# A first full kernel for a macaron block: routed and shared feed-forward, causal attention, and a second routed and shared feed-forward, all in fp32

A Trainium2 kernel in Tile, reviewed for correctness before it was run.

## The reference

~~~python
import numpy as np
import jax
import jax.numpy as jnp
def _softmax(x, axis=-1):
    return jax.nn.softmax(x, axis=axis)
def _gelu(x):
    return jax.nn.gelu(x, approximate=True)
def _silu(x):
    return jax.nn.silu(x)
def _sigmoid(x):
    return jax.nn.sigmoid(x)
def _layernorm(x, axis=-1, eps=1e-05):
    m = jnp.mean(x, axis=axis, keepdims=True)
    v = jnp.var(x, axis=axis, keepdims=True)
    return (x - m) / jnp.sqrt(v + eps)
def _scatter_add(tgt, idx, src, axis=0):
    return tgt.at[idx].add(src)
def _segment_sum(src, seg, n):
    return jax.ops.segment_sum(src, seg, n)
kernel_name = 'mk_macaron_d1_jaxref_r8_2745a8'
def setup_inputs(seed: int=0):
    np.random.seed(seed)
    _w = jnp.asarray
    def _L0_attn_setup():
        import jax, jax.numpy as jnp
        import numpy as np
        import math
        HIDDEN = 256
        NUM_HEADS = 16
        HEAD_SIZE = HIDDEN // NUM_HEADS
        BATCH = 2
        SEQ = 256
        key = jax.random.key(seed)
        k_x, k_wq, k_bq, k_wo, k_bo = jax.random.split(key, 5)
        scale_in = 1.0 / math.sqrt(HIDDEN)
        return {'x': jax.random.normal(k_x, (BATCH, SEQ, HIDDEN), dtype=jnp.float32), 'Wqkv': jax.random.normal(k_wq, (HIDDEN, 3 * HIDDEN), dtype=jnp.float32) * scale_in, 'bqkv': jax.random.normal(k_bq, (3 * HIDDEN,), dtype=jnp.float32) * 0.01, 'Wo': jax.random.normal(k_wo, (HIDDEN, HIDDEN), dtype=jnp.float32) * scale_in, 'bo': jax.random.normal(k_bo, (HIDDEN,), dtype=jnp.float32) * 0.01}
    _L0_attn_in = _L0_attn_setup()
    def _L0_ffn_setup():
        import jax, jax.numpy as jnp
        import numpy as np
        HIDDEN = 256
        N_EXPERTS = 8
        N_SHARED = 2
        TOP_K = 2
        MOE_FF = 176
        SHARED_FF = N_SHARED * MOE_FF
        SCALE = 2.5
        BATCH, SEQ = (2, 128)
        key = jax.random.key(seed)
        ks = jax.random.split(key, 8)
        s = 0.02
        return {'hidden_states': jax.random.normal(ks[0], (BATCH, SEQ, HIDDEN), jnp.float32), 'gate_w': jax.random.normal(ks[1], (N_EXPERTS, HIDDEN), jnp.float32) * s, 'shared_wg': jax.random.normal(ks[2], (SHARED_FF, HIDDEN), jnp.float32) * s, 'shared_wu': jax.random.normal(ks[3], (SHARED_FF, HIDDEN), jnp.float32) * s, 'shared_wd': jax.random.normal(ks[4], (HIDDEN, SHARED_FF), jnp.float32) * s, 'exp_wg': jax.random.normal(ks[5], (N_EXPERTS, MOE_FF, HIDDEN), jnp.float32) * s, 'exp_wu': jax.random.normal(ks[6], (N_EXPERTS, MOE_FF, HIDDEN), jnp.float32) * s, 'exp_wd': jax.random.normal(ks[7], (N_EXPERTS, HIDDEN, MOE_FF), jnp.float32) * s}
    _L0_ffn_in = _L0_ffn_setup()
    _d = {'L0_attn_x': _L0_attn_in['x'], 'L0_attn_Wqkv': _L0_attn_in['Wqkv'], 'L0_attn_bqkv': _L0_attn_in['bqkv'], 'L0_attn_Wo': _L0_attn_in['Wo'], 'L0_attn_bo': _L0_attn_in['bo'], 'L0_ffn_gate_w': _L0_ffn_in['gate_w'], 'L0_ffn_shared_wg': _L0_ffn_in['shared_wg'], 'L0_ffn_shared_wu': _L0_ffn_in['shared_wu'], 'L0_ffn_shared_wd': _L0_ffn_in['shared_wd'], 'L0_ffn_exp_wg': _L0_ffn_in['exp_wg'], 'L0_ffn_exp_wu': _L0_ffn_in['exp_wu'], 'L0_ffn_exp_wd': _L0_ffn_in['exp_wd']}
    _x0 = _d['L0_attn_x']
    _d['L0_attn_x'] = jax.random.normal(jax.random.fold_in(jax.random.key(seed), 1), (4, 512, 256), dtype=_x0.dtype)
    del _x0
    return _d
def reference(L0_attn_x, L0_attn_Wqkv, L0_attn_bqkv, L0_attn_Wo, L0_attn_bo, L0_ffn_gate_w, L0_ffn_shared_wg, L0_ffn_shared_wu, L0_ffn_shared_wd, L0_ffn_exp_wg, L0_ffn_exp_wu, L0_ffn_exp_wd):
    def _L0_attn_ref(x, Wqkv, bqkv, Wo, bo):
        import jax, jax.numpy as jnp
        import numpy as np
        import math
        HIDDEN = 256
        NUM_HEADS = 16
        HEAD_SIZE = HIDDEN // NUM_HEADS
        BATCH = 2
        SEQ = 256
        b, s, _ = x.shape
        kqv = x @ Wqkv + bqkv
        kqv = kqv.reshape(b, s, 3, NUM_HEADS, HEAD_SIZE)
        q = kqv[:, :, 0]
        k = kqv[:, :, 1]
        v = kqv[:, :, 2]
        scores = jnp.einsum('bsnh,btnh->bnst', k, q) / math.sqrt(HEAD_SIZE)
        ones = jnp.ones_like(scores)
        scores = jnp.triu(scores) + -10000.0 * jnp.tril(ones, k=-1)
        attn = jax.nn.softmax(scores, axis=2)
        out = jnp.einsum('bnkq,bknh->bqnh', attn, v)
        out = out.reshape(b, s, NUM_HEADS * HEAD_SIZE)
        return out @ Wo + bo
    def _L0_ffn_ref(hidden_states, gate_w, shared_wg, shared_wu, shared_wd, exp_wg, exp_wu, exp_wd):
        import jax, jax.numpy as jnp
        import numpy as np
        HIDDEN = 256
        N_EXPERTS = 8
        N_SHARED = 2
        TOP_K = 2
        MOE_FF = 176
        SHARED_FF = N_SHARED * MOE_FF
        SCALE = 2.5
        BATCH, SEQ = (2, 128)
        B, S, D = hidden_states.shape
        T = B * S
        xf = hidden_states.reshape(T, D)
        scores = jax.nn.sigmoid(xf @ gate_w.T)
        topk_w, topk_idx = jax.lax.top_k(scores, TOP_K)
        topk_w = topk_w / (topk_w.sum(axis=-1, keepdims=True) + 1e-20)
        topk_w = topk_w * SCALE
        shared_out = jax.nn.silu(xf @ shared_wg.T) * (xf @ shared_wu.T) @ shared_wd.T
        h = jax.nn.silu(jnp.einsum('td,efd->etf', xf, exp_wg)) * jnp.einsum('td,efd->etf', xf, exp_wu)
        all_out = jnp.einsum('etf,edf->etd', h, exp_wd)
        picked = all_out[topk_idx, jnp.arange(T)[:, None]]
        routed_out = (topk_w[..., None] * picked).sum(axis=1)
        return (shared_out + routed_out).reshape(B, S, D)
    x = L0_attn_x
    x = x + 0.5 * _L0_ffn_ref(_layernorm(x, axis=-1), L0_ffn_gate_w, L0_ffn_shared_wg, L0_ffn_shared_wu, L0_ffn_shared_wd, L0_ffn_exp_wg, L0_ffn_exp_wu, L0_ffn_exp_wd)
    x = x + _L0_attn_ref(_layernorm(x, axis=-1), L0_attn_Wqkv, L0_attn_bqkv, L0_attn_Wo, L0_attn_bo)
    x = x + 0.5 * _L0_ffn_ref(_layernorm(x, axis=-1), L0_ffn_gate_w, L0_ffn_shared_wg, L0_ffn_shared_wu, L0_ffn_shared_wd, L0_ffn_exp_wg, L0_ffn_exp_wu, L0_ffn_exp_wd)
    return x
_drawn_inputs = setup_inputs
def setup_inputs(seed=0):
    import zlib
    import numpy as np
    out = dict(_drawn_inputs(seed))
    spreads = {}
    factors = {'L0_attn_bqkv': 4.878,
     'L0_attn_bo': 5.872,
     'L0_ffn_gate_w': 8.569,
     'L0_ffn_shared_wg': 2.893,
     'L0_ffn_shared_wu': 2.862,
     'L0_ffn_shared_wd': 2.857,
     'L0_ffn_exp_wg': 2.721,
     'L0_ffn_exp_wu': 2.692,
     'L0_ffn_exp_wd': 2.679}
    for name, (base, spread) in spreads.items():
        noise = np.random.default_rng([zlib.crc32(name.encode()), seed]).standard_normal(out[name].shape)
        drawn = base * np.exp(spread * noise) if base else spread * noise
        out[name] = jnp.asarray(drawn.astype(out[name].dtype))
    for name, factor in factors.items():
        out[name] = (out[name] * factor).astype(out[name].dtype)
    return out
~~~

## The kernel

A first version; none has passed the check yet.

The kernel keeps the four sequences in SBUF and runs both MoE layers sparsely. Normalised tokens are scattered by expert into a DRAM table, processed in 39 blocks of 128 rows with weights picked by register, and scattered back to be combined with their gates. Attention packs two heads into each 32-row strip, adds the softmax shift through a spare row of q and k, and overlaps the stages with a fixed PE order. Declared independence between the scatters keeps the many indirect DMAs from being serialised.

~~~python
from contextlib import ExitStack
import concourse.bass as bass
import concourse.tile as tile
from concourse import mybir
from concourse.masks import make_causal_mask, make_identity, make_lower_triangular
from concourse._compat import with_exitstack
F32 = mybir.dt.float32
I32 = mybir.dt.int32
U32 = mybir.dt.uint32
PE = mybir.EngineType.PE
SP = mybir.EngineType.SP
AF = mybir.ActivationFunctionType
ALU = mybir.AluOpType
AX = mybir.AxisListType
PSUM = bass.MemoryType.PSUM
DRAM = bass.MemoryType.DRAM
P = 128
B = 4
S = 512
D = 256
NT = S // P
KD = D // P
H = 16
HD = 16
NG = 4
NH = 2
E = 8
FE = 176
FS = 352
NC = 3
G2 = 2 * FE
FH = FE // 2
T = B * S
W = D + 16
ROWS = T + P
PADROW = E * ROWS
NB = T * 2 // P + E - 1
EPS = 1e-5
SCALE = 2.5
MASKED = -10000.0
DROP = -1e30
BIG = 3e38
def rows_of(c):
    return min(P, FS - c * P)
@with_exitstack
def macaron(ctx: ExitStack, tc: tile.TileContext, x_in, wqkv_in, bqkv_in, wo_in, bo_in, gate_in,
            swg_in, swu_in, swd_in, egu_in, ewd_in, out):
    nc = tc.nc
    const = ctx.enter_context(tc.tile_pool(name="const", bufs=1))
    work = ctx.enter_context(tc.tile_pool(name="work", bufs=2))
    dram = ctx.enter_context(tc.tile_pool(name="dram", bufs=1, space=DRAM))
    ps = ctx.enter_context(tc.tile_pool(name="ps", bufs=4, space=PSUM))
    def banks(name, shape=(P, 2, S)):
        return ps.tile(list(shape), F32, tag="ring", name=name, padded_shape=[P, 2, S])
    xs = [const.tile([P, NT, D], F32, name=f"x{b}") for b in range(B)]
    def load_x(b, eng):
        eng.dma_start(out=xs[b], in_=x_in[b].rearrange("(n p) d -> p n d", p=P))
    gw = const.tile([P, KD, E], F32, name="gw")
    wsg = const.tile([P, KD, FS], F32, name="wsg")
    wsu = const.tile([P, KD, FS], F32, name="wsu")
    wsd = const.tile([P, NC, D], F32, name="wsd")
    wgu = const.tile([P, KD, E * G2], F32, name="wgu")
    wd = const.tile([FH, 2, E * D], F32, name="wd")
    wqkv = const.tile([P, KD, 3 * D], F32, name="wqkv")
    wo = const.tile([P, KD, D], F32, name="wo")
    bv = const.tile([P, D], F32, name="bv")
    bo = const.tile([P, D], F32, name="bo")
    bqk = const.tile([P, 2, NH], F32, name="bqk")
    load_x(0, nc.sync)
    load_x(1, nc.scalar)
    nc.sync.dma_start(out=gw, in_=gate_in.rearrange("(k p) e -> p k e", p=P))
    nc.scalar.dma_start(out=wsg, in_=swg_in.rearrange("(k p) f -> p k f", p=P))
    nc.sync.dma_start(out=wsu, in_=swu_in.rearrange("(k p) f -> p k f", p=P))
    load_x(2, nc.sync)
    nc.sync.dma_start(out=wsd[:, 0:2, :], in_=swd_in[0:2 * P, :].rearrange("(c p) d -> p c d", p=P))
    nc.sync.dma_start(out=wsd[0:FS - 2 * P, 2, :], in_=swd_in[2 * P:FS, :])
    load_x(3, nc.sync)
    for lo in (0, E * G2 // 2):
        hi = lo + E * G2 // 2
        nc.sync.dma_start(out=wgu[:, :, lo:hi], in_=egu_in[:, lo:hi].rearrange("(k p) f -> p k f", p=P))
    nc.sync.dma_start(out=wd, in_=ewd_in.rearrange("(c p) n -> p c n", p=FH))
    ident = const.tile([P, P], F32, name="ident")
    make_identity(nc, ident)
    eps = const.tile([P, 1], F32, name="eps")
    nc.vector.memset(eps, EPS)
    desc = const.tile([P, NT, E], F32, name="desc")
    for e in range(E):
        nc.vector.memset(desc[:, :, e:e + 1], float(E - e))
    nc.gpsimd.dma_start(out=wqkv, in_=wqkv_in.rearrange("(k p) n -> p k n", p=P))
    nc.gpsimd.dma_start(out=wo, in_=wo_in.rearrange("(k p) n -> p k n", p=P))
    nc.gpsimd.dma_start(out=bv, in_=bqkv_in[2 * D:3 * D].partition_broadcast(P))
    nc.gpsimd.dma_start(out=bo, in_=bo_in.partition_broadcast(P))
    with nc.allow_non_contiguous_dma(reason="512 biases, once"):
        nc.gpsimd.dma_start(out=bqk, in_=bqkv_in[0:2 * D].rearrange("(s h p) -> p s h", s=2, h=NH))
    own = const.tile([P, 2], F32, name="own")
    extra = const.tile([P, 2], F32, name="extra")
    blocks = ident.rearrange("p (r c) -> p r c", c=32)
    for v in range(2):
        nc.vector.tensor_reduce(own[:, v:v + 1], blocks[:, :, 16 * v:16 * v + 16], AX.XY, ALU.add)
        at0 = 16 * (1 - v)
        nc.vector.tensor_reduce(extra[:, v:v + 1], blocks[:, :, at0:at0 + 1], AX.XY, ALU.add)
    qscale = const.tile([P, 2], F32, name="qscale")
    nc.vector.tensor_scalar(qscale, extra, -0.25, 0.25, ALU.mult, ALU.add)
    qbias = const.tile([P, 2, NH], F32, name="qbias")
    kbias = const.tile([P, 2, NH], F32, name="kbias")
    for v in range(2):
        nc.vector.tensor_scalar(qbias[:, v], bqk[:, 0], qscale[:, v:v + 1], None, ALU.mult)
        nc.vector.tensor_scalar(
            kbias[:, v], bqk[:, 1], own[:, v:v + 1], extra[:, v:v + 1], ALU.mult, ALU.add
        )
    causal = const.tile([P, P], F32, name="causal")
    make_causal_mask(nc, causal, mask_val=DROP)
    later = const.tile([P, P], F32, name="later")
    make_lower_triangular(nc, later, val=1.0, diag=False)
    ones = const.tile([P, P], F32, name="ones")
    nc.gpsimd.memset(ones, 1.0)
    nfloor = const.tile([P, NT], F32, name="nfloor")
    nc.gpsimd.memset(nfloor, -MASKED)
    nc.gpsimd.affine_select(
        out=nfloor, in_=nfloor, compare_op=ALU.not_equal, fill=BIG,
        base=-(S - 1), pattern=[[P, NT]], channel_multiplier=1,
    )
    def numbers(pool, name, pattern, base=0, channel=0):
        t = pool.tile([P] + [n for _, n in pattern], F32, name=name)
        nc.gpsimd.iota(t, pattern=pattern, base=base, channel_multiplier=channel,
                       allow_small_or_imprecise_dtypes=True)
        return t
    token = numbers(const, "token", [[P, B * NT]], channel=1)
    first_row = numbers(const, "first_row", [[0, NT], [ROWS, E]])
    blank = const.tile([P, W], F32, name="blank")
    nc.gpsimd.memset(blank, 0.0)
    nc.gpsimd.iota(blank[:, D:D + 1], pattern=[[0, 1]], base=T, channel_multiplier=1,
                   allow_small_or_imprecise_dtypes=True)
    nc.gpsimd.memset(blank[:, D + 1:D + 2], -1.0)
    dispatched, returned = {}, {}
    for layer in (0, 2):
        dispatched[layer] = dram.tile([PADROW + P, W], F32, name=f"dispatched{layer}")
        returned[layer] = dram.tile([2 * T + P, D], F32, name=f"returned{layer}")
        nc.gpsimd.dma_start(out=dispatched[layer][PADROW:PADROW + P, :], in_=blank)
    spread = []
    for v in range(2):
        t = const.tile([P, NT, 4, 32], F32, name=f"spread{v}")
        nc.gpsimd.memset(t, 0.0)
        spread.append(t)
    def norm(b, pool=None):
        x = xs[b]
        st = work.tile([P, NT, 6], F32, tag="st", name="st")
        mv = work.tile([P, NT, 2], F32, tag="mv", name="mv")
        for t in range(NT):
            nc.vector.bn_stats(st[:, t, :], x[:, t, :])
        for t in range(NT):
            nc.vector.bn_aggr(mv[:, t, :], st[:, t, :])
        sd = work.tile([P, NT], F32, tag="sd", name="sd")
        nc.scalar.activation(sd, mv[:, :, 1], AF.Sqrt, bias=eps)
        rs = work.tile([P, NT], F32, tag="rs", name="rs")
        nc.vector.reciprocal(rs, sd)
        xn = (pool or work).tile([P, NT, W], F32, tag="xn", name="xn", bufs=3 if pool else 1)
        for t in range(NT):
            nc.vector.tensor_scalar(
                xn[:, t, 0:D], x[:, t, :], mv[:, t, 0:1], rs[:, t:t + 1], ALU.subtract, ALU.mult
            )
        return xn
    def transposed(src, tag, bufs):
        dst = work.tile([P, KD, S], F32, tag=tag, name=tag, bufs=bufs)
        pt = banks("pt")
        for k in range(KD):
            for t in range(NT):
                nc.tensor.transpose(pt[:, k, t * P:(t + 1) * P], src[:, t, k * P:(k + 1) * P], ident)
            if k % 2 == 0:
                nc.vector.tensor_copy(dst[:, k, :], pt[:, k])
            else:
                nc.scalar.copy(dst[:, k, :], pt[:, k])
        return dst
    counts, gates = {}, {}
    def moved(layer, ins):
        tc.declare_no_dep(ins, group=f"moved{layer}", reason="distinct rows")
        tc.add_to_no_dep_group(f"moved{layer}", ins)
        moves[layer].append(ins)
    moves = {0: [], 2: []}
    backs = {0: [], 2: []}
    SYNC = mybir.DependencyInfo(mybir.DependencyClass.Sync, mybir.DependencyReason.DATA)
    def after(ins, others):
        for o in others:
            tc.add_manual_dep(ins, o.name, SYNC, reason="rows written through indices")
    def route(layer, b, xn, xnT):
        pl = banks("pl")[:, 0, 0:NT * E].rearrange("p (t e) -> p t e", e=E)
        for t in range(NT):
            for k in range(KD):
                nc.tensor.matmul(
                    pl[:, t, :], lhsT=xnT[:, k, t * P:(t + 1) * P], rhs=gw[:, k, :],
                    start=(k == 0), stop=(k == KD - 1),
                )
        def small(tag, shape=(P, NT, E)):
            return work.tile(list(shape), F32, tag=tag, name=tag)
        def over(v):
            return v.unsqueeze(2).to_broadcast([P, NT, E])
        sc = small("r_sc")
        nc.scalar.activation(sc, pl, AF.Sigmoid)
        best = small("r_best", (P, 2, NT))
        hot = small("r_hot", (P, 2, NT, E))
        def first_of_max(src, n, km):
            m = best[:, n]
            nc.vector.tensor_reduce(m, src, AX.X, ALU.max)
            eq = small(f"r_eq{n}")
            nc.vector.tensor_tensor(eq, src, over(m), ALU.is_equal)
            nc.vector.tensor_tensor(eq, eq, desc, ALU.mult)
            nc.vector.tensor_reduce(km, eq, AX.X, ALU.max)
            nc.vector.tensor_tensor(hot[:, n], eq, over(km), ALU.is_equal)
        nc.gpsimd.memset(xn[:, :, D + 2:W], 0.0)
        nc.gpsimd.tensor_copy(xn[:, :, D], token[:, NT * b:NT * (b + 1)])
        k1 = small("r_k1", (P, NT))
        first_of_max(sc, 0, k1)
        nc.gpsimd.tensor_copy(xn[:, :, D + 1], k1)
        rest = small("r_rest")
        nc.vector.scalar_tensor_tensor(rest, hot[:, 0], -4.0, sc, ALU.mult, ALU.add)
        first_of_max(rest, 1, small("r_k2", (P, NT)))
        both = small("r_both")
        nc.vector.tensor_tensor(both, hot[:, 0], hot[:, 1], ALU.add)
        if b == 0:
            counts[layer] = const.tile([P, B * NT + 1, E], F32, name=f"counts{layer}")
            nc.vector.memset(counts[layer][:, 0], 0.0)
        cum = counts[layer]
        for t in range(NT):
            n = b * NT + t
            nc.vector.tensor_tensor(cum[:, n + 1], cum[:, n], both[:, t], ALU.add)
        return xn, hot, both, best
    def place(layer, b, routed):
        xn, hot, both, best = routed
        cum = counts[layer][:, b * NT:(b + 1) * NT]
        pp = banks("pp")[:, 0, 0:NT * E]
        nc.tensor.matmul(pp, lhsT=later, rhs=both.rearrange("p t e -> p (t e)"), start=True, stop=False)
        nc.tensor.matmul(pp, lhsT=ones, rhs=cum.rearrange("p t e -> p (t e)"), start=False, stop=True)
        row = work.tile([P, NT, E], F32, tag="r_row", name="r_row")
        nc.vector.tensor_tensor(row, pp.rearrange("p (t e) -> p t e", e=E), first_row, ALU.add)
        sel = work.tile([P, 2, NT, E], F32, tag="r_sel", name="r_sel")
        nc.vector.tensor_tensor(sel, hot, row.unsqueeze(1).to_broadcast([P, 2, NT, E]), ALU.mult)
        dest = work.tile([P, 2, NT], F32, tag="r_dest", name="r_dest")
        nc.vector.tensor_reduce(dest, sel, AX.X, ALU.add)
        at = work.tile([P, 2, NT], U32, tag="r_at", name="r_at")
        nc.vector.tensor_copy(at, dest)
        for t in range(NT):
            for n in range(2):
                moved(layer, nc.gpsimd.indirect_dma_start(
                    out=dispatched[layer][:], out_offset=bass.IndirectOffsetOnAxis(ap=at[:, n, t:t + 1], axis=0),
                    in_=xn[:, t, :], in_offset=None,
                ).ins)
        den = work.tile([P, NT], F32, tag="r_den", name="r_den")
        nc.vector.scalar_tensor_tensor(den, best[:, 0], 1e-20, best[:, 1], ALU.add, ALU.add)
        rec = work.tile([P, NT], F32, tag="r_rec", name="r_rec")
        nc.vector.reciprocal(rec, den)
        gate = work.tile([P, 2, NT], F32, tag="gate", name="gate", bufs=B + 1)
        nc.vector.scalar_tensor_tensor(
            gate, best, 0.5 * SCALE, rec.unsqueeze(1).to_broadcast([P, 2, NT]), ALU.mult, ALU.mult
        )
        gates[layer, b] = gate
    def plan(fp, layer):
        total = banks("total")[:, 0, 0:E]
        nc.tensor.matmul(total, lhsT=ones, rhs=counts[layer][:, B * NT], start=True, stop=True)
        def small(name, shape, dt=F32):
            return fp.tile(list(shape), dt, tag=name, name=name)
        pads = small("p_pads", (P, E), I32)
        nc.vector.tensor_tensor(pads, total, first_row[:, 0], ALU.add)
        filled = numbers(fp, "filled", [[0, E], [P, T // P]])
        block = numbers(fp, "block", [[1, NB], [0, E]])
        block_row = numbers(fp, "block_row", [[P, NB]])
        one8 = small("one8", (P, E))
        nc.gpsimd.memset(one8, 1.0)
        more = small("p_more", (P, E, T // P))
        nc.vector.tensor_tensor(
            more, total.unsqueeze(2).to_broadcast([P, E, T // P]), filled, ALU.is_gt
        )
        need = small("p_need", (P, E))
        nc.vector.tensor_reduce(need, more, AX.X, ALU.add)
        end = small("p_end", (P, E))
        nc.vector.tensor_tensor_scan(end, one8, need, 0.0, ALU.mult, ALU.add)
        ends = end.unsqueeze(1).to_broadcast([P, NB, E])
        past = small("p_past", (P, NB, E))
        nc.vector.tensor_tensor(past, block, ends, ALU.is_ge)
        ex = small("p_ex", (P, NB))
        nc.vector.tensor_reduce(ex, past, AX.X, ALU.add)
        nc.vector.tensor_tensor(past, past, ends, ALU.mult)
        st = small("p_st", (P, NB))
        nc.vector.tensor_reduce(st, past, AX.X, ALU.max)
        row = small("p_row", (P, NB))
        nc.vector.scalar_tensor_tensor(row, st, -float(P), block_row, ALU.mult, ALU.add)
        nc.vector.scalar_tensor_tensor(row, ex, float(ROWS), row, ALU.mult, ALU.add)
        rows_i = small("p_rows", (P, NB), I32)
        nc.vector.tensor_scalar(rows_i, row, float(PADROW), None, ALU.min)
        gu_i = small("p_gu", (P, NB), I32)
        nc.vector.tensor_scalar(gu_i, ex, E - 1.0, float(G2), ALU.min, ALU.mult)
        d_i = small("p_d", (P, NB), I32)
        nc.vector.tensor_scalar(d_i, ex, E - 1.0, float(D), ALU.min, ALU.mult)
        number = small("p_number", (P, NB))
        nc.vector.tensor_scalar(number, ex, -1.0, float(E), ALU.mult, ALU.add)
        for e in range(E):
            r = value(pads[0:1, e:e + 1], SP, PADROW - P)
            moved(layer, nc.sync.dma_start(out=dispatched[layer][bass.ds(r, P), :], in_=blank).ins)
        return rows_i, gu_i, d_i, number
    def value(ap, engine, top):
        return nc.values_load(
            ap, engines=[engine], min_val=0, max_val=top,
            skip_runtime_bounds_check_because="the table is made from counts that add up to the tokens",
        )
    def experts(fp, layer, table):
        rows_i, gu_i, d_i, number = table
        pairs = [list(range(j, min(j + 2, NB))) for j in range(0, NB, 2)]
        xbs, ids, xTs, hbs, hTs = {}, {}, {}, {}, {}
        def load(p):
            xb = fp.tile([P, 2, W], F32, tag="xb", name="xb", bufs=5)
            n = len(pairs[p])
            for i, j in enumerate(pairs[p]):
                r = value(rows_i[0:1, j:j + 1], SP, PADROW)
                ins = nc.sync.dma_start(out=xb[:, i], in_=dispatched[layer][bass.ds(r, P), :]).ins
                after(ins, moves[layer])
            xbs[p] = xb
            second = fp.tile([P, 2], F32, tag="second", name="second", bufs=3)
            j = pairs[p][0]
            nc.vector.tensor_tensor(
                second[:, 0:n], xb[:, 0:n, D + 1], number[:, j:j + n], ALU.not_equal
            )
            to = fp.tile([P, 2], U32, tag="to", name="to", bufs=6)
            nc.vector.scalar_tensor_tensor(
                to[:, 0:n], second[:, 0:n], float(T), xb[:, 0:n, D], ALU.mult, ALU.add
            )
            ids[p] = to
        def turn_rows(p):
            xb, n = xbs.pop(p), len(pairs[p])
            pt = banks("xt")[:, 0].rearrange("p (i k q) -> p i k q", i=2, k=KD)
            for i in range(n):
                for k in range(KD):
                    nc.tensor.transpose(pt[:, i, k], xb[:, i, k * P:(k + 1) * P], ident)
            xT = fp.tile([P, 2, KD, P], F32, tag="xT", name="xT", bufs=2)
            nc.scalar.copy(xT[:, 0:n], pt[:, 0:n])
            xTs[p] = xT
        def gate_up(p):
            xT, n = xTs.pop(p), len(pairs[p])
            gu = banks("gu")
            for i, j in enumerate(pairs[p]):
                o = value(gu_i[0:1, j:j + 1], PE, (E - 1) * G2)
                for k in range(KD):
                    nc.tensor.matmul(
                        gu[:, i, 0:G2], lhsT=xT[:, i, k], rhs=wgu[:, k, bass.ds(o, G2)],
                        start=(k == 0), stop=(k == KD - 1),
                    )
            a = fp.tile([P, 2, FE], F32, tag="ab", name="ab", bufs=2)
            nc.scalar.activation(a[:, 0:n], gu[:, 0:n, 0:FE], AF.Silu)
            hb = fp.tile([P, 2, FE], F32, tag="hb", name="hb", bufs=2)
            nc.vector.tensor_tensor(hb[:, 0:n], a[:, 0:n], gu[:, 0:n, FE:G2], ALU.mult)
            hbs[p] = hb
        def turn_hidden(p):
            hb, n = hbs.pop(p), len(pairs[p])
            pt = banks("ht")[0:FH, 0].rearrange("p (i c q) -> p i c q", i=2, c=2)
            for i in range(n):
                for c in range(2):
                    nc.tensor.transpose(pt[:, i, c], hb[:, i, c * FH:(c + 1) * FH], ident)
            hT = fp.tile([FH, 2, 2, P], F32, tag="hT", name="hT", bufs=2)
            nc.vector.tensor_copy(hT[:, 0:n], pt[:, 0:n])
            hTs[p] = hT
        def down(p):
            hT, n, to = hTs.pop(p), len(pairs[p]), ids.pop(p)
            py = banks("yb")[:, 0].rearrange("p (i d) -> p i d", d=D)
            for i, j in enumerate(pairs[p]):
                o = value(d_i[0:1, j:j + 1], PE, (E - 1) * D)
                for c in range(2):
                    nc.tensor.matmul(
                        py[:, i], lhsT=hT[:, i, c], rhs=wd[:, c, bass.ds(o, D)],
                        start=(c == 0), stop=(c == 1),
                    )
            y = fp.tile([P, 2, D], F32, tag="yb", name="yb", bufs=3)
            nc.scalar.copy(y[:, 0:n], py[:, 0:n])
            for i in range(n):
                ins = nc.gpsimd.indirect_dma_start(
                    out=returned[layer][:], out_offset=bass.IndirectOffsetOnAxis(ap=to[:, i:i + 1], axis=0),
                    in_=y[:, i], in_offset=None,
                ).ins
                tc.declare_no_dep(ins, group=f"back{layer}", reason="distinct rows")
                tc.add_to_no_dep_group(f"back{layer}", ins)
                backs[layer].append(ins)
        AHEAD = 3
        N = len(pairs)
        for p in range(AHEAD):
            load(p)
        for s in range(N + 3):
            if s + AHEAD < N:
                load(s + AHEAD)
            for f, p in ((turn_rows, s), (gate_up, s - 1), (turn_hidden, s - 2), (down, s - 3)):
                if 0 <= p < N:
                    f(p)
    def combine(fp, layer, b, last):
        x, gate = xs[b], gates[layer, b]
        ys = fp.tile([P, 2, NT, D], F32, tag="ys", name="ys", bufs=2)
        for n in range(2):
            lo = n * T + b * S
            ins = nc.sync.dma_start(
                out=ys[:, n], in_=returned[layer][lo:lo + S, :].rearrange("(t p) d -> p t d", p=P)
            ).ins
            after(ins, backs[layer])
        for q in range(NT // 2):
            for t in (2 * q, 2 * q + 1):
                for n in range(2):
                    nc.vector.scalar_tensor_tensor(
                        x[:, t], ys[:, n, t], gate[:, n, t:t + 1], x[:, t], ALU.mult, ALU.add
                    )
            if last:
                nc.sync.dma_start(
                    out=out[b, 2 * q * P:(2 * q + 2) * P, :].rearrange("(n p) d -> p n d", p=P),
                    in_=x[:, 2 * q:2 * q + 2],
                )
    hs = {}
    def shared_up(b, xnT, c):
        m = rows_of(c)
        gu = banks("gs")
        for i, w in enumerate((wsg, wsu)):
            for k in range(KD):
                nc.tensor.matmul(
                    gu[:m, i, :], lhsT=w[:, k, c * P:c * P + m], rhs=xnT[:, k, :],
                    start=(k == 0), stop=(k == KD - 1),
                )
        a = work.tile([P, S], F32, tag="a", name="a", bufs=2)
        nc.scalar.activation(a[:m], gu[:m, 0, :], AF.Silu)
        h = work.tile([P, S], F32, tag="h", name="h", bufs=NC + 1)
        nc.vector.tensor_tensor(h[:m], a[:m], gu[:m, 1, :], ALU.mult)
        hs[b, c] = h
    def shared_down(b, q):
        po = banks("po")[:, 0].rearrange("p (i d) -> p i d", d=D)
        for i in range(2):
            t = 2 * q + i
            for c in range(NC):
                m = rows_of(c)
                nc.tensor.matmul(
                    po[:, i, :], lhsT=hs[b, c][:m, t * P:(t + 1) * P], rhs=wsd[:m, c, :],
                    start=(c == 0), stop=(c == NC - 1),
                )
        xv = xs[b][:, 2 * q:2 * q + 2, :]
        nc.vector.scalar_tensor_tensor(xv, po, 0.5, xv, ALU.mult, ALU.add)
    LEAD = 6
    TILES = [3, 2, 0, 1]
    def attention(ap, xnT_of, prepare, following):
        qs, ks, vas, mxs, nms, oTs, prs = {}, {}, {}, {}, {}, {}, {}
        def project(b, half):
            xnT = xnT_of[b]
            pq = banks("pq")
            for s in range(2):
                for k in range(KD):
                    c0 = s * D + half * P
                    nc.tensor.matmul(
                        pq[:, s], lhsT=wqkv[:, k, c0:c0 + P], rhs=xnT[:, k, :],
                        start=(k == 0), stop=(k == KD - 1),
                    )
            q = ap.tile([P, 2, S], F32, tag="qT", name="qT", bufs=3)
            kt = ap.tile([P, 2, S], F32, tag="kT", name="kT", bufs=3)
            for v in range(2):
                nc.vector.tensor_scalar(
                    q[:, v], pq[:, 0], qscale[:, v:v + 1], qbias[:, v, half:half + 1], ALU.mult, ALU.add
                )
                nc.scalar.activation(
                    kt[:, v], pq[:, 1], AF.Identity, bias=kbias[:, v, half:half + 1], scale=own[:, v:v + 1]
                )
            qs[b, half], ks[b, half] = q, kt
        def values(b, i):
            if i == 0:
                va = ap.tile([P, NT, H, 32], F32, tag="va", name="va", bufs=2)
                nc.gpsimd.memset(va, 0.0)
                nc.gpsimd.memset(va[:, :, :, 0:1], 1.0)
                vas[b] = va
                mxs[b] = ap.tile([P, NT, H], F32, tag="mx", name="mx", bufs=2)
                nms[b] = ap.tile([P, NT, H], F32, tag="nm", name="nm", bufs=2)
                x = xs[b]
                nc.gpsimd.tensor_tensor(x, x, bo.unsqueeze(1).to_broadcast([P, NT, D]), ALU.add)
            xnT, va = xnT_of[b], vas[b]
            pv = banks("pv")
            for n in range(2):
                t = 2 * i + n
                for k in range(KD):
                    nc.tensor.matmul(
                        pv[:, n, 0:D], lhsT=xnT[:, k, t * P:(t + 1) * P],
                        rhs=wqkv[:, k, 2 * D:3 * D], start=(k == 0), stop=(k == KD - 1),
                    )
                nc.vector.tensor_tensor(
                    va[:, t, :, 1:1 + HD], pv[:, n, 0:D].rearrange("p (h d) -> p h d", d=HD),
                    bv.rearrange("p (h d) -> p h d", d=HD), ALU.add,
                )
        def rows(r):
            return slice(32 * r, 32 * r + 32)
        def max_pair(w, pair):
            b, g, t = w // 16, w // 4 % 4, TILES[w % 4]
            half, v, n = g // 2, g % 2, (t + 1) * P
            sc = banks("sm")
            for i in range(2):
                r = rows(2 * pair + i)
                nc.tensor.matmul(
                    sc[:, i, :n], lhsT=qs[b, half][r, v, t * P:n], rhs=ks[b, half][r, v, 0:n],
                    start=True, stop=True,
                )
            dg = sc[:, :, t * P:n]
            nc.vector.tensor_tensor(dg, dg, causal.unsqueeze(1).to_broadcast([P, 2, P]), ALU.add)
            h = 4 * g + 2 * pair
            nc.vector.tensor_reduce(mxs[b][:, t, h:h + 2], sc[:, :, :n], AX.X, ALU.max)
        def spread_out(j):
            b, g = j // 4, j % 4
            hs = slice(4 * g, 4 * g + 4)
            nc.vector.scalar_tensor_tensor(
                nms[b][:, :, hs], mxs[b][:, :, hs], -1.0,
                nfloor.unsqueeze(2).to_broadcast([P, NT, 4]), ALU.mult, ALU.min,
            )
            nc.vector.tensor_copy(spread[g % 2][:, :, :, 16 * (1 - g % 2)], nms[b][:, :, hs])
        def shift(j):
            b, g = j // 4, j % 4
            q, sp = qs[b, g // 2], spread[g % 2]
            pm = banks("pm")[:, 0]
            for t in range(NT):
                nc.tensor.transpose(pm[:, t * P:(t + 1) * P], sp[:, t].rearrange("p r c -> p (r c)"), ident)
            nc.vector.tensor_tensor(q[:, g % 2], q[:, g % 2], pm, ALU.add)
        def exp_pair(w, pair):
            b, g, c = w // 16, w // 4 % 4, w % 4
            half, v, n = g // 2, g % 2, S - c * P
            if pair == 0:
                prs[w] = ap.tile([P, 4, n], F32, tag=f"pr{c}", name=f"pr{c}", bufs=2 if c < 2 else 1)
            pr = prs[w]
            sc = banks("se")
            for i in range(2):
                r = rows(2 * pair + i)
                nc.tensor.matmul(
                    sc[:, i, :n], lhsT=ks[b, half][r, v, c * P:(c + 1) * P], rhs=qs[b, half][r, v, c * P:S],
                    start=True, stop=True,
                )
            nc.scalar.activation(pr[:, 2 * pair:2 * pair + 2], sc[:, :, :n], AF.Exp)
            dg = pr[:, 2 * pair:2 * pair + 2, 0:P]
            nc.gpsimd.affine_select(
                out=dg, in_=dg, compare_op=ALU.is_ge, fill=0.0,
                base=0, pattern=[[0, 2], [1, P]], channel_multiplier=-1,
            )
        def weigh(j):
            b, g = j // 4, j % 4
            if g == 0:
                oTs[b] = ap.tile([P, NG, S], F32, tag="oT", name="oT")
            av = banks("av")[:, 0]
            for c in range(NT):
                pr = prs.pop(4 * j + c)
                for r in range(4):
                    nc.tensor.matmul(
                        av[rows(r), c * P:S], lhsT=vas[b][:, c, 4 * g + r, :], rhs=pr[:, r],
                        start=(c == 0), stop=(c == NT - 1),
                    )
            nc.scalar.copy(oTs[b][:, g, :], av)
        ats, aTs, wes = {}, {}, {}
        def masked_weight(b):
            we = ap.tile([P, NT, H], F32, tag="we", name="we", bufs=2)
            nc.vector.tensor_scalar(we, nms[b], -MASKED, MASKED, ALU.min, ALU.add)
            nc.scalar.activation(we, we, AF.Exp)
            wes[b] = we
            ats[b] = ap.tile([P, NT, D], F32, tag="at", name="at")
        def normalize(b, t):
            va, we, at = vas[b], wes[b], ats[b]
            both = banks("pw")
            pw = both[:, 0, 0:H * (1 + HD)].rearrange("p (h d) -> p h d", d=1 + HD)
            for c in range(t, NT):
                nc.tensor.matmul(
                    pw, lhsT=(later if c == t else ones), rhs=va[:, c, :, 0:1 + HD],
                    start=(c == t), stop=(c == NT - 1),
                )
            pa = both[:, 1]
            for g in range(NG):
                nc.tensor.transpose(pa[:, g * P:(g + 1) * P], oTs[b][:, g, t * P:(t + 1) * P], ident)
            o = ap.tile([P, H, 1 + HD], F32, tag="o", name="o", bufs=2)
            nc.vector.tensor_tensor(o, pw, we[:, t].unsqueeze(2).to_broadcast([P, H, 1 + HD]), ALU.mult)
            nc.vector.tensor_tensor(
                o, o, pa.rearrange("p (h d) -> p h d", d=32)[:, :, 0:1 + HD], ALU.add
            )
            rc = ap.tile([P, H], F32, tag="rc", name="rc", bufs=2)
            nc.vector.reciprocal(rc, o[:, :, 0])
            nc.vector.tensor_tensor(
                at[:, t].rearrange("p (h d) -> p h d", d=HD), o[:, :, 1:1 + HD],
                rc.unsqueeze(2).to_broadcast([P, H, HD]), ALU.mult,
            )
        def turn(b):
            aTs[b] = transposed(ats[b], "fT", 2)
        def output(b):
            aT, x = aTs[b], xs[b]
            py = banks("py").rearrange("p i (j d) -> p (i j) d", d=D)
            for t in range(NT):
                for k in range(KD):
                    nc.tensor.matmul(
                        py[:, t], lhsT=aT[:, k, t * P:(t + 1) * P], rhs=wo[:, k, :],
                        start=(k == 0), stop=(k == KD - 1),
                    )
            for i in range(2):
                xv = x[:, 2 * i:2 * i + 2]
                nc.vector.tensor_tensor(xv, xv, py[:, 2 * i:2 * i + 2], ALU.add)
        beside = {}
        def at_step(s, f, *args):
            beside.setdefault(s, []).append((f, args))
        NW = 16 * B
        for b in range(B):
            first = 16 * b - LEAD
            if b:
                for n, (f, args) in enumerate(
                    [(project, (b, 0)), (values, (b, 0)), (values, (b, 1)), (project, (b, 1))]
                ):
                    at_step(first - 6 + n, f, *args)
                for n in range(2):
                    at_step(first - 9 + n, prepare, b, n)
            for n in range(NT):
                at_step(16 * b + 18 + n, normalize, b, n)
            at_step(16 * b + 17, masked_weight, b)
            at_step(16 * b + 22, turn, b)
            at_step(16 * b + 24, output, b)
            for n in range(3 if b > 1 else 3 + NC + 2):
                at_step(16 * b + 26 + 2 * n, following, b, n)
        for j in range(4 * B):
            ready = 4 * j + 4 - LEAD
            at_step(ready, spread_out, j)
            at_step(4 * j - 1, shift, j)
            at_step(4 * j + 5, weigh, j)
        project(0, 0)
        values(0, 0)
        project(0, 1)
        values(0, 1)
        for s in range(-LEAD, 16 * B + 18):
            for f, args in beside.get(s, []):
                f(*args)
            w = s + LEAD
            for pair in range(2):
                if w < NW:
                    max_pair(w, pair)
                if 0 <= s < NW:
                    exp_pair(s, pair)
    rowsT, routed, normed, ready = {}, {}, {}, {}
    def take_in(layer, b, i, pool=None):
        if i == 0:
            normed[b] = norm(b, pool)
        elif i == 1:
            xn = normed.pop(b)
            rowsT[b] = transposed(xn, "fT", 2)
            routed[b] = route(layer, b, xn, rowsT[b])
        else:
            place(layer, b, routed.pop(b))
    def shared(b, i):
        if i < NC:
            shared_up(b, rowsT[b], i)
        else:
            shared_down(b, i - NC)
    def prepare(b, i):
        if i == 0:
            normed[b] = norm(b)
        else:
            ready[b] = transposed(normed.pop(b), "xnT", 2)
    def following(b, i):
        if i < 3:
            take_in(2, b, i)
        else:
            shared(b, i - 3)
    ALL = range(NC + 2)
    def run_shared(b, pieces=ALL):
        for i in pieces:
            shared(b, i)
    with tc.manual_schedule(engines={PE}):
        with tc.tile_pool(name="experts0", bufs=1) as fp:
            def take(b, i):
                take_in(0, b, i, fp)
            take(0, 0)
            take(0, 1)
            take(1, 0)
            take(1, 1)
            run_shared(0, range(0, 2))
            take(0, 2)
            run_shared(0, range(2, NC + 2))
            take(2, 0)
            take(2, 1)
            take(1, 2)
            run_shared(1)
            take(3, 0)
            take(3, 1)
            take(2, 2)
            run_shared(2, range(0, 2))
            take(3, 2)
            table = plan(fp, 0)
            run_shared(2, range(2, NC + 2))
            experts(fp, 0, table)
            for b in range(B):
                combine(fp, 0, b, False)
                if b == 0:
                    prepare(0, 0)
            run_shared(3)
            prepare(0, 1)
        with tc.tile_pool(name="attention", bufs=1) as ap:
            attention(ap, ready, prepare, following)
        with tc.tile_pool(name="experts2", bufs=1) as fp:
            table = plan(fp, 2)
            run_shared(2)
            experts(fp, 2, table)
            run_shared(3)
            for b in range(B):
                combine(fp, 2, b, True)
def kernel(**inputs):
    import numpy as np
    import concourse.bacc as bacc
    from concourse.bass_utils import run_bass_kernel_spmd
    a = {k.split("_", 1)[1]: np.asarray(v) for k, v in inputs.items()}
    heads = np.arange(D).reshape(NH, 4, 2, HD).transpose(0, 2, 1, 3).reshape(D)
    cols = np.concatenate([np.arange(2 * D), 2 * D + heads])
    given = {
        "x": a["attn_x"],
        "wqkv": a["attn_Wqkv"][:, cols],
        "bqkv": a["attn_bqkv"][cols],
        "wo": a["attn_Wo"][heads],
        "bo": a["attn_bo"],
        "gate": a["ffn_gate_w"].T,
        "swg": a["ffn_shared_wg"].T,
        "swu": a["ffn_shared_wu"].T,
        "swd": a["ffn_shared_wd"].T,
        "egu": np.concatenate([a["ffn_exp_wg"], a["ffn_exp_wu"]], axis=1).reshape(E * G2, D).T,
        "ewd": a["ffn_exp_wd"].transpose(2, 0, 1).reshape(FE, E * D),
    }
    nc = bacc.Bacc("TRN2", target_bir_lowering=False, num_devices=1)
    arrays, args = {}, []
    for name, v in given.items():
        v = np.ascontiguousarray(v)
        arrays[f"in_{name}"] = v
        args.append(nc.dram_tensor(f"in_{name}", v.shape, mybir.dt.from_np(v.dtype), kind="ExternalInput").ap())
    args.append(nc.dram_tensor("out", (B, S, D), F32, kind="ExternalOutput").ap())
    with tile.TileContext(nc) as tc:
        macaron(tc, *args)
    r = run_bass_kernel_spmd(nc, [arrays], core_ids=[0])
    return r.results[0]["out"]
~~~

## The check

The check is the build for the chip, then a run in the instruction-level simulator with its race detector on. The run must end, and the outputs must be finite and agree with the reference within bounds. The ways it can end:

A. it passes
B. a data race: two accesses to the same memory (SBUF, PSUM or DRAM) that nothing orders, a PSUM bank conflict among them
C. a semaphore race: a wait that different increments can meet, or an increment or clear that is not ordered with a wait and can change what the wait sees
D. deadlock or hang: instructions wait on each other for ever, whether the build finds the cycle, the simulator stops, or the run times out
E. NaN or inf turns up in an output or on the way
F. wrong values: finite, but they differ from the reference by more than the check allows
G. a read of memory that was never written or still holds another tile's data, or an access out of bounds
H. the build refuses the kernel: no space, an operand or instruction that the hardware rules do not allow, or a check of the builder such as low-precision accumulation
I. the chip stops the program with an error

## The review, before the run

**SBUF space.** `const` is about 83.0 KB, `work` about 36.4 KB and `attention` about 91.9 KB. That totals roughly 211.3 KB against about 212,800 usable bytes. It fits with 32-byte padding, but tightly.

**PSUM.** `ring` is 4 × 2 banks, which is all eight. Accumulation groups sharing a bank run one after another. In `weigh` the four interleaved groups sit in different quadrants, and the Trainium skill's PSUM page clears bits per bank and quadrant, so `start=(c == 0)` is sound. The K=32 pairs write separate banks.

**Slots against the fixed PE order.**
- `qT` has 3 buffers. `project(1,1)` at step 7 precedes `exp_pair(7)`, the last reader of (0,0). Only the evacuation waits, and three ring slots remain, so there is no cycle.
- `to` has 6 buffers with 7 wanted at `load(s+3)`. Its write waits for `down(s-3)`, which does not need it.
- `fT` at step 76 takes the slot freed by `output(3)` at step 72, because slots come from a free pool.
- `oT`, `pr2`, `pr3`, `va` and `xn` are each last read before their next first write in code order.

**Attention maths.** `own`, `extra` and `qscale` give k·q/4 plus the shift. The `heads` permutation matches `4 * g + r`, and `wo` rows are permuted the same way. The −10000 entries are restored by `masked_weight` and `later`/`ones`. Safe.

**Routing maths.** `first_of_max` breaks ties to the lowest index. Ranks are unique, and NB = 39 covers the worst sum of ceilings. `pads` puts 128 blank rows after each expert's rows, at most row 17280 + 128. No unwritten row is read.

**Dispatch table.** The scatters and blank writes in group `moved` touch truly distinct rows. Every load waits for them all through `after(ins, moves[layer])`. Safe.

**Return table, the place that deserves least trust.** Each scatter in `down` is declared free of the others: `tc.declare_no_dep(ins, group=f"back{layer}", reason="distinct rows")`. That holds for real tokens, which go to t or T + t. It does not hold for blanks.

A blank row carries T + i in column D and −1 in column D + 1. `second` is therefore 1 and `to` = T + T + i = 4096 + i. Every expert's padded last block writes rows 4096, 4097 and so on. A wholly blank block writes all of 4096..4223.

With 4096 assignments over eight experts, about 36 of 39 blocks are typically used. Blocks 36 and 37 then form one pair, both read `PADROW`, and both scatter to the same 128 rows. The two `indirect_dma_start` calls are issued back to back with the same destinations.

Nothing orders them:
- The group declaration removes the write-after-write edge.
- `yb` has 3 buffers, so slot reuse only orders pairs three apart.
- `after(ins, backs[layer])` orders the combine reads, not the scatters among themselves.
- Sharing the GpSimd queue is not an order: the Trainium skill's DMA page says two DMAs through one engine may land out of order.

The output never reads those rows, so values would be right. A byte-exact race detector covering DRAM would still report two unordered writes. It escapes only if the detector honours the declaration or treats the queue as ordered.

**Other doubts.** SP is not manually scheduled, so up to 39 `values_load` results could be hoisted and held in registers together. Routing flips from fp32 rounding are improbable, since the second-to-third gap is rarely below 1e-5. Layernorm, gates, shared branch and residual order match the reference.

Chances: A 0.34, B 0.41, C 0.02, D 0.05, E 0.01, F 0.04, G 0.03, H 0.09, I 0.01.

Forecast: B

## The result

The version failed with a data race.

~~~text
RaceCondition: Single-core race (core 0)
WRITE(returned0_152) without proper synchronization with prior op WRITE(returned0_152) that updates DMASW6_49 to 144, but this WRITE only waited on DMASW6_49 >= 128. Both are SDMA packets (numbered per (queue, engine) ring, over the whole run, in the order their producers registered them): prior is packet #70 on SWDGE queue 0 (qPoolDynamic) engine 13; current is packet #74 on SWDGE queue 0 (qPoolDynamic) engine 8: different SDMA engines of one queue, and nothing but a waited semaphore orders packets across engines. Remedy: wait the earlier DMA's semaphore before issuing the later one, or keep  [cut]
Prior Instruction I-1886 :  PL DMACopy wait:S[DMASW6_49]>=128 out=[dt.float32@returned0_152_set:[[256, 4224], [1, 256]]] in=[dt.float32@yb_1879_set+256:[[512, 128], [1, 256]], dt.uint32@to_1501_set+1:[[2, 128], [1, 1]], R[Pool_last_index_1884]] queue=qPoolDynamic mode=Copy oob_is_err=True cce_op=AluOpType.bypass single_packet=False ant_dge_precooked=False  update:S[DMASW6_49]+=16
Current Instruction I-1968 :  PL DMACopy wait:S[DMASW2_49]>=144 out=[dt.float32@returned0_152_set:[[256, 4224], [1, 256]]] in=[dt.float32@yb_1961_set+256:[[512, 128], [1, 256]], dt.uint32@to_1623_set+1:[[2, 128], [1, 1]], R[Pool_last_index_1966]] queue=qPoolDynamic mode=Copy oob_is_err=True cce_op=AluOpType.bypass single_packet=False ant_dge_precooked=False  update:S[DMASW2_49]+=16
~~~

## The repair

A later version passed the same check. Against the failing version:

~~~diff
--- before.py
+++ after.py
@@ -371,7 +371,7 @@
             for i in range(n):
                 ins = nc.gpsimd.indirect_dma_start(
                     out=returned[layer][:], out_offset=bass.IndirectOffsetOnAxis(ap=to[:, i:i + 1], axis=0),
-                    in_=y[:, i], in_offset=None,
+                    in_=y[:, i], in_offset=None, bounds_check=2 * T - 1, oob_is_err=False,
                 ).ins
                 tc.declare_no_dep(ins, group=f"back{layer}", reason="distinct rows")
                 tc.add_to_no_dep_group(f"back{layer}", ins)
~~~

## Why

**The fault.** The scatter in `down` is declared independent of all others in its layer: `tc.declare_no_dep(ins, group=f"back{layer}", reason="distinct rows")`. The reason is true of tokens and false of padding.

A token's row carries its number t in column D. `second` is 0 or 1, so it goes to row t or T + t, and no two assignments share a row.

A padding row comes from `blank`. Its column D is T + i (`base=T, channel_multiplier=1`) and its column D + 1 is −1. No entry of `number` is negative, so `second` is 1 and `to` becomes T + T + i = 4096 + i. `plan` writes the same `blank` after every expert's rows, with i starting again at 0. Every partly filled last block therefore writes row 4096 and up, and a block read at `PADROW` writes all of 4096 to 4223.

**The message.** It names two writes of `returned0`. Both read `yb...+256` and `to...+1`, so each is the i = 1 scatter of its pair, from two different `yb` tiles.

The numbers allow a count. Before `down`, GpSimd issues seven plain DMAs (`wqkv`, `wo`, `bv`, `bo`, `bqk` and two blanks) and 4 × 4 × 2 = 32 scatters in `place`, 39 in all. Take one packet per DMA, numbered from 0, with the eight software-DMA semaphores used in turn. Packet 70 then falls on semaphore 6 and raises it to 9 × 16 = 144. Packet 74 falls on semaphore 2 and first waits for that semaphore's previous use, 144. Both agree with the message.

The two are then scatters 31 and 35 of `down`, counted from 0: the second blocks of pairs 15 and 17, which are blocks 31 and 35.

Those pairs are two apart. `yb` has `bufs=3`, so the copy of pair 18 is the first to wait for pair 15's scatter. Pair 17 waits for neither scatter of pair 15, and the declaration took away the write-after-write edge that would have ordered them. The current scatter had only `DMASW6_49 >= 128` behind it, which is the use before the prior write.

**The repair.** One line changes: `bounds_check=2 * T - 1, oob_is_err=False`. Token destinations end at 2T − 1 = 4095 and padding destinations begin at 4096. Padding indices are now out of bounds and no longer an error, so those rows are dropped.

The writes that remain go to distinct rows, which makes the unchanged declaration true. This is a cure rather than a silencing: the overlapping writes no longer take place, while the check still covers all the others. `combine` reads only rows below 2T, so nothing reads the rows that are no longer written. The 128 spare rows of `returned` have lost their use.

That the later version passes also shows that the detector finds no unordered overlap among the writes to rows 0 to 4095 that remain.

**Not settled.** The counts per expert are not printed, so it is not known whether block 35 was a last partial block or a wholly blank one. Why this pair was reported before any other is also open; the message speaks of packets on different SDMA engines, and its advice is cut off.

## On a chip

The unordered writes would occur on a chip too: the Trainium skill's DMA page says that nothing orders DMAs across the 16 engines, so which scatter lands last in rows 4096 to 4223 would not be fixed. By the code every padding row enters the experts as zeros and works out to zero, so the data left there would be zero in any order. By the code the output would not suffer, because `combine` reads only rows below 2T. No chip run is shown.

## The review in hindsight

The review chose B and named the cause. The deciding step was to test the stated reason on blank rows: "It does not hold for blanks", followed by `to` = T + T + i = 4096 + i for every expert. Its remark that "slot reuse only orders pairs three apart" also fits, since the packet count puts the reported scatters two pairs apart.

The worked example was another collision. It took blocks 36 and 37, both read at `PADROW` and scattered from one pair. The tool reported i = 1 scatters of two different pairs, which the count makes blocks 31 and 35. The general sentence, "Every expert's padded last block writes rows 4096, 4097 and so on", covers that case if block 35 was a partial one, and the review's next sentence, on wholly blank blocks, covers the other. Following it through with four to five blocks per expert, which an even spread of tokens gives, would have brought out collisions between pairs about two apart as well.

The review left open whether the detector honours the declaration or treats the queue as ordered. The run shows that it does neither for these two writes.

## What to carry to other kernels

When scatters are declared independent because their rows are distinct, work out the destination of every row they carry, padding included. Padding sent to a shared sink breaks the claim even if nothing reads the sink. Such a declaration removes the edge at build but does not stop the race detector from comparing the bytes at run, and a shared DMA queue orders nothing across SDMA engines. Dropping the padding through the bounds check made the claim true here.
